# A change to a kernel

A Trainium2 kernel in Tile. Each change is traced through the code before it is run; then its result is given, and at the end why.

## The inputs

The reference program's inputs, by name, type and shape:

~~~text
L0_attn_X: float32 [1, 1024, 256]
L0_attn_ln_w: float32 [256]
L0_attn_ln_b: float32 [256]
L0_attn_W_in: float32 [256, 768]
L0_attn_W_out: float32 [256, 256]
L0_ffn_Wg: float32 [8, 256, 256]
L0_ffn_Wu: float32 [8, 256, 256]
L0_ffn_Wd: float32 [8, 256, 256]
L0_ffn_Ga: float32 [2, 256, 64]
L0_ffn_Gb: float32 [2, 64, 256]
L0_ffn_Ua: float32 [2, 256, 64]
L0_ffn_Ub: float32 [2, 64, 256]
L0_ffn_Da: float32 [2, 256, 64]
L0_ffn_Db: float32 [2, 64, 256]
L0_ffn_Wr: float32 [256, 8]
L0_ffn_temperature: float32 [1]
L1_attn_Wq: float32 [256, 2048]
L1_attn_Wk: float32 [256, 2048]
L1_attn_Wv: float32 [256, 2048]
L1_attn_Wb: float32 [256, 16]
L1_attn_bb: float32 [16]
L1_attn_Wg: float32 [256, 2048]
L1_attn_Wo: float32 [2048, 256]
L1_attn_qconv_w: float32 [2048, 4]
L1_attn_qconv_b: float32 [2048]
L1_attn_kconv_w: float32 [2048, 4]
L1_attn_kconv_b: float32 [2048]
L1_attn_qn_w: float32 [128]
L1_attn_qn_b: float32 [128]
L1_attn_kn_w: float32 [128]
L1_attn_kn_b: float32 [128]
L1_ffn_gate_weight: float32 [16, 256]
L1_ffn_gate_up_weights: float32 [16, 352, 256]
L1_ffn_down_weights: float32 [16, 256, 176]
L1_ffn_shared_gate_up: float32 [704, 256]
L1_ffn_shared_down: float32 [256, 352]
~~~

## The kernel

This version passes the check below. Parts that the changes do not touch are left out, as marked.

~~~python
import math
from contextlib import ExitStack
import concourse.bass as bass
import concourse.tile as tile
from concourse import mybir
from concourse.masks import make_identity
from concourse._compat import with_exitstack
F32, I32, U32 = mybir.dt.float32, mybir.dt.int32, mybir.dt.uint32
AF = mybir.ActivationFunctionType
ALU = mybir.AluOpType
AX = mybir.AxisListType
PSUM = bass.MemoryType.PSUM
P = 128
T = 1024
TT = T // P
HALF = 512
D = 256
KC = D // P
EPS = 1e-5
H = 16
DH = 16
SLOT = 32
ROT = DH // 2
DK = 128
HG = 2
E0, F0, R0, NL = 8, 256, 64, 2
E1, F1, TOP1 = 16, 176, 4
FS = 2 * F1
SP1 = 14
CP, CT = 112, 3
CAP = CP * CT
SLOTS = SP1 * T
SPARE = 16 * T
FD = FS + (E1 - SP1) * F1
FG1 = 4
UNITS = ((0, 2), (2, 2), (4, 4))
L1F = [(lo, min(FG1 * P, FD - lo)) for lo in range(0, FD, FG1 * P)]
FT = F1 - P
UP = 64
GW = 2 * P + UP + FT
SW = KC * GW + 2 * D
S3 = 3
XW, XID, XR = D, D + SP1, D + 16
G_CENTER = 1.0 / math.e
G_LOWER = 0.5 - math.log(4.0 / 3.0)
G_UPPER = 0.5
C_LNW, C_LNB, C_QCW, C_KCW, C_QCB, C_KCB, C_QNW, C_QNB, C_KNW, C_KNB, C_ALL = (
    0, 2, 4, 68, 132, 148, 164, 165, 166, 167, 168,
)
class Net:
    def __init__(self, ctx, tc, a, out):
        self.tc, self.nc, self.a, self.out = tc, tc.nc, a, out
        nc = self.nc
        self.const = ctx.enter_context(tc.tile_pool(name="const", bufs=1))
        self.keep = ctx.enter_context(tc.tile_pool(name="keep", bufs=1))
        self.wpool = ctx.enter_context(tc.tile_pool(name="wts", bufs=2))
        self.small = ctx.enter_context(tc.tile_pool(name="small", bufs=4))
        self.row = ctx.enter_context(tc.tile_pool(name="row", bufs=3))
        self.dram = ctx.enter_context(tc.tile_pool(name="dram", bufs=1, space=bass.MemoryType.DRAM))
        self.x = self.keep.tile([P, TT, D], F32, name="x")
        self.acc = self.keep.tile([P, TT, D], F32, name="acc")
        self.hT = self.keep.tile([P, KC, T], F32, name="hT")
        xin = a["x"].rearrange("(t p) d -> p t d", p=P)
        def load_x(i):
            nc.sync.dma_start(out=self.x[:, 2 * i : 2 * i + 2, :], in_=xin[:, 2 * i : 2 * i + 2, :])
        self.load_x = load_x
        self.cp = self.const.tile([P, C_ALL], F32, name="cp")
# ... lines 68 to 70 left out
        self.ident = self.const.tile([P, P], F32, name="ident")
        make_identity(nc, self.ident)
        self.nhalf = self.const.tile([P, TT], F32, name="nhalf")
        nc.gpsimd.memset(self.nhalf, -0.5)
        self.mv0 = self.const.tile([P, TT, 2], F32, name="mv0")
        self.mvs = self.const.tile([P, 3, TT, 2], F32, name="mvs")
        self.rss = self.const.tile([P, 3, TT], F32, name="rss")
        self.norms = [0] * (TT // 2)
        self.rs0 = self.const.tile([P, TT], F32, name="rs0")
# ... lines 80 to 84 left out
        with tc.tile_pool(name="late", reuse_waits="tile", bufs=1) as late:
            self.w_out = late.tile([P, KC, D], F32, name="w_out")
            self.oT = late.tile([P, H * SLOT // P, T], F32, name="oT")
            with tc.tile_pool(name="awts", reuse_waits="tile", bufs=1) as aw:
                self.w_in = aw.tile([P, KC, 3 * D], F32, name="w_in")
                self.rope = aw.tile([P, TT, 3, ROT], F32, name="rope")
                nc.sync.dma_start(out=self.w_in, in_=a["w_in"].rearrange("(k p) f -> p k f", p=P))
                nc.sync.dma_start(out=self.rope, in_=a["rope"].rearrange("(t p) j c -> p t j c", p=P))
                self.low = aw.tile([NL * R0, 6, D], F32, name="low")
                self.attention0()
            self.experts0()
        with tc.tile_pool(name="route", reuse_waits="tile", bufs=1) as self.route:
# ... lines 97 to 106 left out
        for _ in range(2):
# ... lines 108 to 112 left out
    def load_next(self, after=None):
# ... lines 114 to 117 left out
        w = self.wpool.tile([P, 3 * FG1 * D], F32, tag="w", name=f"w_{kind}_{g}")
        def put(at, n, *shape):
            v = w[:, at : at + n]
            if len(shape) == 2:
                return v.rearrange("p (a b) -> p a b", a=shape[0])
            return v.rearrange("p (a b c) -> p a b c", a=shape[0], b=shape[1])
# ... lines 124 to 162 left out
    def scales(self, srcs):
        nc = self.nc
        n = len(srcs)
        mv = self.small.tile([P, n, 2], F32, tag="mv", name="mv")
        for i, src in enumerate(srcs):
            st = self.small.tile([P, 6], F32, tag="st", name="st")
            nc.vector.bn_stats(st, src)
            nc.vector.bn_aggr(mv[:, i, :], st)
        ve, rs, nb = (self.small.tile([P, n], F32, tag=t, name=t) for t in ("ve", "rs", "nb"))
# ... lines 172 to 175 left out
    def pair(self, v, tp):
        return [v[:, 2 * tp + i, :] for i in range(2)]
    def pinned(self, ins):
        return self.tc.keep_in_program_order(ins)
    def turning(self, ps, tp, acc=None):
        nc, pinned = self.nc, self.pinned
        xs, accs = self.pair(self.x, tp), self.pair(self.acc, tp)
        def small(tag, *shape):
            return self.small.tile([P, 2, *shape], F32, tag=tag, name=tag)
        def stats(mv, i, src):
            st = self.small.tile([P, 6], F32, tag="st", name="st")
            pinned(nc.vector.bn_stats(st, src))
            pinned(nc.vector.bn_aggr(mv[:, i, :], st))
        def scale(mv, rs):
            ve = small("ve")
            pinned(nc.vector.tensor_scalar(ve, mv[:, :, 1], EPS, None, ALU.add))
            nc.gpsimd.tensor_tensor(rs, ve, self.nhalf[:, 0:2], ALU.pow)
        n = self.norms[tp]
# ... lines 194 to 202 left out
        yield
        mv2, rs2 = small("mv", 2), small("rs")
        for i, x in enumerate(xs):
            pinned(nc.vector.scalar_tensor_tensor(x, accs[i], rs[:, i : i + 1], x, ALU.mult, ALU.add))
            yield
            stats(mv2, i, x)
            yield
        scale(mv2, rs2)
        yield
        nb = small("nb")
        pinned(nc.vector.scalar_tensor_tensor(nb, mv2[:, :, 0], -1.0, rs2, ALU.mult, ALU.mult))
        yield
        if n == 2:
            h = self.hrow[:, 2 * tp : 2 * tp + 2, 0:D]
        else:
            h = self.row.tile([P, 2, D], F32, tag="h2", name="h")
        for i, x in enumerate(xs):
            nc.scalar.activation(
                h[:, i, :], x, AF.Identity, scale=rs2[:, i : i + 1], bias=nb[:, i : i + 1]
            )
        ps = (yield) or ps
        self.turn(ps, h, tp)
        yield
    SCALED, NORMED, PIECES = 5, 10, 12
    def turn(self, ps, h, tp):
        nc = self.nc
        pt = ps.tile([P, KC, 2, P], F32, tag="b1", name="pt")
        for i in range(2):
            for k in range(KC):
                nc.tensor.transpose(pt[:, k, i, :], h[:, i, k * P : (k + 1) * P], self.ident)
        nc.scalar.copy(
            self.hT[:, :, 2 * tp * P : (2 * tp + 2) * P], pt.rearrange("p k i t -> p k (i t)")
        )
    def turn_over(self, ps, tts):
        def take(t, n):
            for _ in range(n):
                next(t)
        t = self.turning(ps, tts[0] // 2)
        if tts[0] // 2 % 2 == 0:
            take(t, self.SCALED)
            self.first_pair = t
            return
        first = self.first_pair
        take(first, self.NORMED - self.SCALED)
        take(t, self.SCALED)
        take(first, self.PIECES - self.NORMED)
        take(t, self.PIECES - self.SCALED)
        for t in (first, t):
            self.todo.extend([None, None, lambda ps, t=t: t.send(ps)])
    def shifted(self):
        nc = self.nc
        lost = self.small.tile([P, 3, TT], F32, tag="lost", bufs=1, name="lost")
        shift = self.small.tile([P, TT], F32, tag="shift", bufs=1, name="shift")
        nc.gpsimd.tensor_tensor(lost, self.mvs[:, :, :, 0], self.rss, ALU.mult)
        nc.gpsimd.tensor_tensor(shift, lost[:, 0, :], lost[:, 1, :], ALU.add)
        nc.gpsimd.tensor_tensor(shift, shift, lost[:, 2, :], ALU.add)
        nc.gpsimd.tensor_scalar(shift, shift, -1.0, None, ALU.mult)
        for tt in range(TT):
            x = self.x[:, tt, :]
            self.pinned(nc.scalar.activation(x, x, AF.Identity, bias=shift[:, tt : tt + 1]))
    def catch_up(self, ps, n):
        while self.todo and n > 0:
            step = self.todo.pop(0)
            if step is not None:
                step(ps)
            n -= 1
    def turn_out(self, ps, tts):
        nc = self.nc
        rs, nb = self.scales([self.acc[:, tt, :] for tt in tts])
        outv = self.out.rearrange("(t p) d -> p t d", p=P)
        for i, tt in enumerate(tts):
            x, acc = self.x[:, tt, :], self.acc[:, tt, :]
            nc.scalar.activation(
                acc, acc, AF.Identity, scale=rs[:, i : i + 1], bias=nb[:, i : i + 1]
            )
            nc.vector.tensor_tensor(x, x, acc, ALU.add)
            nc.sync.dma_start(out=outv[:, tt, :], in_=x)
    def merged(self, ps):
        nc = self.nc
        views = self.loaded[0]
        for e in range(NL):
            r = slice(e * R0, (e + 1) * R0)
            for i in range(3):
                pl = ps.tile([P, KC, D], F32, tag="b1", name="pl")
# ... lines 287 to 294 left out
    def normed0(self, tts):
# ... lines 296 to 298 left out
        for i, tt in enumerate(tts):
            st = self.small.tile([P, 6], F32, tag="st", name="st")
            nc.vector.bn_stats(st, self.x[:, tt, :])
            nc.vector.bn_aggr(mv[:, i, :], st)
        ve, rsx = (self.small.tile([P, n], F32, tag=t, name=t) for t in ("ve0", "rsx0"))
# ... lines 304 to 306 left out
        for i, tt in enumerate(tts):
            xn = self.row0.tile([P, D], F32, tag="h", bufs=6, name="xn")
# ... lines 309 to 313 left out
    def normed_by_channel(self, tt, xn, ps):
        nc = self.nc
        pt = ps.tile([P, KC, P], F32, tag="b1", name="pt")
        for k in range(KC):
            nc.tensor.transpose(pt[:, k, :], xn[:, k * P : (k + 1) * P], self.ident)
        for k in range(KC):
            nc.scalar.activation(
                self.hT[:, k, tt * P : (tt + 1) * P], pt[:, k, :], AF.Identity,
                scale=self.cp[:, C_LNW + k : C_LNW + k + 1],
                bias=self.cp[:, C_LNB + k : C_LNB + k + 1],
            )
    def project0(self, tt, ps, qk, va, rotate):
        nc = self.nc
        pq = ps.tile([P, 2 * D], F32, tag="b1", name="pq")
        pv = ps.tile([P, D], F32, tag="b1", name="pv")
# ... lines 329 to 336 left out
        ra = self.row0.tile([P, 2 * H, ROT], F32, tag="ra", bufs=2, name="ra")
        rb = self.row0.tile([P, 2 * H, ROT], F32, tag="rb", bufs=2, name="rb")
# ... lines 339 to 343 left out
        if rotate is not nc.vector:
            turn = self.row0.tile([P, 2 * H, ROT], F32, tag="rc", bufs=2, name="rc")
# ... lines 346 to 352 left out
    def attention0(self):
        nc, tc = self.nc, self.tc
        G = P // SLOT
        NG = H // G
        QT = TT // 2
        with ExitStack() as ctx:
            self.row0 = ctx.enter_context(tc.tile_pool(name="a_row", reuse_waits="tile", bufs=2))
            big = ctx.enter_context(tc.tile_pool(name="a_big", reuse_waits="tile", bufs=1))
            qkp = ctx.enter_context(tc.tile_pool(name="a_qk", reuse_waits="tile", bufs=2))
            pp = ctx.enter_context(tc.tile_pool(name="a_p", reuse_waits="tile", bufs=6))
            ps = ctx.enter_context(tc.tile_pool(name="a_ps", reuse_waits="tile", bufs=7, space=PSUM))
            pso = ctx.enter_context(tc.tile_pool(name="a_pso", reuse_waits="tile", bufs=1, space=PSUM))
            qk = big.tile([P, TT, 2, H, SLOT], F32, name="qk")
            va = big.tile([P, TT, H, SLOT], F32, name="va")
            oT = self.oT
            kT = big.tile([P, NG, T], F32, name="kT")
# ... lines 369 to 373 left out
            def turned(dst, g, j, hf):
                pt = ps.tile([P, QT, P], F32, tag="b1", name="pt")
                for i in range(QT):
                    s = qk[:, hf * QT + i, j, g * G : (g + 1) * G, :].rearrange("p h c -> p (h c)")
                    nc.tensor.transpose(pt[:, i, :], s, self.ident)
                nc.scalar.copy(dst, pt.rearrange("p a b -> p (a b)"))
            def rows(j):
                return slice(j * SLOT, (j + 1) * SLOT)
            def half(hf):
                return slice(hf * HALF, (hf + 1) * HALF)
# ... lines 384 to 386 left out
            def unsigned(n):
                qh, g = steps[n]
                raws[n] = qkp.tile([P, HALF], F32, tag="qT", bufs=2, name=f"qT_{qh}_{g}")
                turned(raws[n], g, 0, qh)
            def signed(n):
                qh, g = steps[n]
                ready[qh, g] = qkp.tile([P, HALF], F32, tag="qTm", name=f"qTm_{qh}_{g}")
                turned(ready[qh, g], g, 0, qh)
            def largest(first):
# ... lines 396 to 398 left out
                for n, (qh, g) in enumerate(steps):
                    raw = raws.pop(n)
                    pm = self.small.tile([P, QT, G, 2], F32, tag="pm", bufs=2, name="pm")
                    for s, (kh, tt, pair) in enumerate(order):
                        if n == 0 and s == len(order) // 2:
                            turned(kT[:, 0, half(1)], 0, 1, 1)
                        scs = [ps.tile([P, HALF], F32, tag="b1", name="sc") for _ in range(2)]
# ... lines 406 to 435 left out
            def gather(n):
                while sums and n > 0:
                    if len(sums) > 1 and n > 1 and sums[0][0] is sums[1][0]:
                        sums.pop(0)
                        sums.pop(0)[0](slice(0, HALF))
                        n -= 2
                        continue
                    do, c = sums.pop(0)
                    if c is not None:
                        do(c)
                    n -= 1
            def attend(qh, g, alone):
                qm = ready.pop((qh, g))
                po = []
                def summed(st, pe):
                    def do(c):
                        if st == 0:
                            po.append(pso.tile([P, HALF], F32, tag="po", name="po"))
                        for j in range(G):
                            nc.tensor.matmul(
                                po[0][rows(j), c], va[:, st, g * G + j, :], pe[j // 2][:, j % 2, c],
                                start=(st == 0), stop=(st == TT - 1 and c.stop == HALF),
                            )
                        if st == TT - 1 and c.stop == HALF:
                            nc.scalar.copy(oT[:, g, half(qh)], po[0])
# ... lines 461 to 464 left out
                def score(sc, st, j):
                    nc.tensor.matmul(
                        sc, kT[rows(j), g, st * P : (st + 1) * P], qm[rows(j), :],
                        start=True, stop=True,
                    )
                scale = 1.0 / math.sqrt(DH)
                for st in range(TT):
                    pe = {}
                    pairs = list(reversed(range(G // 2)))
                    if alone():
                        scs = []
                        for pair in pairs:
                            pe[pair] = pp.tile([P, 2, HALF], F32, tag="pe", name="pe")
                            for i in range(2):
                                scs.append((pair, i, ps.tile([P, HALF], F32, tag="b1", name="sc")))
# ... lines 480 to 487 left out
                    for pair in pairs:
                        pe[pair] = pp.tile([P, 2, HALF], F32, tag="pe", name="pe")
                        for i in range(2):
                            sc = ps.tile([P, HALF], F32, tag="b1", name="sc")
# ... lines 492 to 500 left out
            def finished_slowly():
                for _ in range(6):
                    yield
                for tp in range(QT // 2):
                    cx = self.row.tile([P, 2, H, DH], F32, tag="h2", name="cx")
# ... lines 506 to 513 left out
                    def acc(i):
                        po = ps.tile([P, D], F32, tag="b1", name="po")
                        projected(2 * tp + i, cT[:, :, i, :], po)
# ... lines 517 to 519 left out
            def by_token(tt, dst, ps):
                pt = ps.tile([P, H, SLOT], F32, tag="b1", name="pt")
                for g in range(NG):
                    nc.tensor.transpose(
                        pt[:, g * G : (g + 1) * G, :].rearrange("p h c -> p (h c)"),
                        oT[:, g, tt * P : (tt + 1) * P], self.ident,
                    )
                rec = self.small.tile([P, H, 1], F32, tag="rec", name="rec")
                self.pinned(nc.vector.reciprocal(rec, pt[:, :, DH : DH + 1]))
                self.pinned(
                    nc.vector.tensor_tensor(dst, pt[:, :, 0:DH], rec.to_broadcast([P, H, DH]), ALU.mult)
                )
            def by_channel(cx, ps):
                cx = cx.rearrange("p i h c -> p i (h c)")
                pc = ps.tile([P, KC, 2, P], F32, tag="b1", name="pc")
                for i in range(2):
                    for k in range(KC):
                        nc.tensor.transpose(pc[:, k, i, :], cx[:, i, k * P : (k + 1) * P], self.ident)
                cT = self.row.tile([P, KC, 2, P], F32, tag="cT", bufs=2, name="cT")
                nc.scalar.copy(cT, pc)
                return cT
            def projected(tt, cT, po):
                for k in range(KC):
                    nc.tensor.matmul(
                        po, cT[:, k, :], self.w_out[:, k, :], start=(k == 0), stop=(k == KC - 1)
                    )
                self.pinned(
                    nc.vector.scalar_tensor_tensor(
                        self.acc[:, tt, :], self.x[:, tt, :], self.rs0[:, tt : tt + 1], po,
                        ALU.mult, ALU.add,
                    )
                )
            def finished(qh):
                tps = range(qh * QT // 2, (qh + 1) * QT // 2)
                cxs = {}
                def one(tp, i, ps):
                    if i == 0:
                        cxs[tp] = self.row.tile([P, 2, H, DH], F32, tag="h2", name="cx")
                    by_token(2 * tp + i, cxs[tp][:, i, :, :], ps)
                def two(tp, ps):
                    cxs[tp] = by_channel(cxs[tp], ps)
                def three(tp, ps):
                    cT = cxs.pop(tp)
                    po = ps.tile([P, 2, D], F32, tag="b1", name="po")
                    for i in range(2):
                        projected(2 * tp + i, cT[:, :, i, :], po[:, i, :])
                    self.turn_over(ps, [2 * tp, 2 * tp + 1])
# ... lines 567 to 579 left out
            def project(tt):
                if tt + 1 < TT:
                    self.normed_by_channel(*xns[tt + 1], ps)
                self.project0(tt, ps, qk, va, nc.vector if tt < 6 else nc.gpsimd)
# ... lines 584 to 586 left out
            def beside():
# ... lines 588 to 596 left out
                ve = self.small.tile([P, TT], F32, tag="ve1", bufs=1, name="ve1")
# ... lines 598 to 602 left out
            def pull():
                nonlocal pulled
                pulled += 1
                return next(ahead)
# ... lines 607 to 627 left out
            for _ in after:
                pass
            self.todo.extend(finished(1))
    def first_k(self, pool, sc, n, k):
        nc = self.nc
        sh = [P, TT, n]
        top = pool.tile([P, TT, 8], F32, name="top8")
        for tt in range(TT):
            nc.vector.max(top[:, tt, :], sc[:, tt, :])
        least = top[:, :, k - 1 : k].to_broadcast(sh)
        within = pool.tile(sh, F32, name="within")
        nc.gpsimd.memset(within, 1.0)
        nc.gpsimd.memset(within[:, :, 0:1], 0.0)
        gt, eq, nth = (pool.tile(sh, F32, name=s) for s in ("gt", "eq", "nth"))
        more = pool.tile([P, TT, 1], F32, name="more")
# ... lines 643 to 653 left out
    def by_token(self, pool, ps, w, n):
        nc = self.nc
        wT = pool.tile([n, T], F32, name="wT")
        for hf in range(2):
            pt = ps.tile([n, 4, P], F32, tag="b1", name="pt")
            for i in range(4):
                nc.tensor.transpose(pt[:, i, :], w[:, hf * 4 + i, :], self.ident)
            nc.scalar.copy(wT[:, hf * HALF : (hf + 1) * HALF], pt.rearrange("n a b -> n (a b)"))
        return wT
    def logits(self, ps, wr, n):
        nc = self.nc
        pl = ps.tile([P, TT, n], F32, tag="b1", name="pl")
        for tt in range(TT):
            for k in range(KC):
                nc.tensor.matmul(
                    pl[:, tt, :], self.hT[:, k, tt * P : (tt + 1) * P], wr[:, k, :],
                    start=(k == 0), stop=(k == KC - 1),
                )
        return pl
    def in_dram(self, name, w, n):
        d = self.dram.tile([n, T], F32, name=name)
        self.nc.sync.dma_start(out=d, in_=w)
        return d
    def gated(self, ps, tmp, wg, wu, mid, m, hf, part=None):
# ... lines 678 to 682 left out
        pg = ps.tile([m, n], F32, tag="b1", name="pg")
        pu = ps.tile([m, n], F32, tag="b1", name="pu")
# ... lines 685 to 687 left out
        sg = tmp.tile([m, n], F32, tag="sg", name="sg")
        nc.scalar.activation(sg, pg, AF.Silu)
        nc.vector.tensor_tensor(mid, sg, pu, ALU.mult)
    def down(self, ps, pieces, first, hf=None, then=None, more=None):
        nc = self.nc
        begin, end = (0, TT) if hf is None else (hf * TT // 2, (hf + 1) * TT // 2)
        units = [list(range(tt, tt + 2)) for tt in range(begin, end, 2)]
        for tts in units:
            po = ps.tile([P, len(tts), D], F32, tag="b1", name="po")
            for i, tt in enumerate(tts):
                at = tt - begin
                for n, (left, right) in enumerate(pieces):
                    nc.tensor.matmul(
                        po[:, i, :], left[:, at * P : (at + 1) * P], right,
                        start=(n == 0), stop=(n == len(pieces) - 1),
                    )
            dst = self.acc[:, tts[0] : tts[-1] + 1, :]
            if more is not None:
                nc.vector.tensor_tensor(dst, more[:, tts[0] : tts[-1] + 1, :], po, ALU.add)
            elif first:
                nc.scalar.copy(dst, po)
            else:
                nc.vector.tensor_tensor(dst, dst, po, ALU.add)
            if then is not None:
                then(ps, tts)
    def experts(self, ps, tmp, midp, groups, route, weigh, then):
        nc = self.nc
        def start(g, tiles, hf):
            mid = midp.tile([P, len(tiles), HALF], F32, tag="mid", name=f"mid_{g}_{hf}")
            return g, tiles, hf, mid
        def gates(half, some=slice(None)):
            g, tiles, hf, mid = half
            for i, (wg, wu, right, m, row) in list(enumerate(tiles))[some]:
                self.gated(ps, tmp, wg, wu, mid[0:m, i, :], m, hf)
                self.catch_up(ps, 2)
                if g > 1:
                    weight(half, i)
        def weight(half, i):
            g, tiles, hf, mid = half
            m, row = tiles[i][3:]
            w = weigh(row, m)
            if w is not None:
                v = mid[0:m, i, :]
                nc.vector.tensor_tensor(v, v, w[0:m, hf * HALF : (hf + 1) * HALF], ALU.mult)
        def down(*parts):
            pieces = [
                (mid[0:m, i, :], right)
                for _, tiles, _, mid in parts
                for i, (wg, wu, right, m, row) in enumerate(tiles)
            ]
            g, _, hf, _ = parts[-1]
            last = g == len(groups) - 1
            self.down(ps, pieces, g == 0, hf, then if last else None)
            if hf == 1:
                self.load_next()
        a, b = groups[0](), groups[1]()
        halves = {}
        for hf in range(2):
            for g, tiles in ((0, a), (1, b)):
                halves[g, hf] = start(g, tiles, hf)
                if (g, hf) == (1, 1):
                    gates(halves[g, hf], slice(0, -2))
                    next(route)
                    gates(halves[g, hf], slice(-2, None))
                else:
                    gates(halves[g, hf])
            self.catch_up(ps, len(self.todo))
            if hf == 0:
                next(route)
        for g in range(2):
            for hf in range(2):
# ... lines 759 to 779 left out
    def experts0(self):
        nc, tc, a = self.nc, self.tc, self.a
        with ExitStack() as ctx:
            one = ctx.enter_context(tc.tile_pool(name="b_one", reuse_waits="tile", bufs=1))
            midp = ctx.enter_context(tc.tile_pool(name="b_mid", reuse_waits="tile", bufs=4))
            tmp = ctx.enter_context(tc.tile_pool(name="b_tmp", reuse_waits="tile", bufs=3))
            wp = ctx.enter_context(tc.tile_pool(name="b_w", reuse_waits="tile", bufs=4))
            ps = ctx.enter_context(tc.tile_pool(name="b_ps", reuse_waits="tile", bufs=8, space=PSUM))
            wr = one.tile([P, KC, E0], F32, name="wr")
            nc.sync.dma_start(out=wr, in_=a["e0_wr"].rearrange("(k p) e -> p k e", p=P))
            temp = one.tile([P, 1], F32, name="temp")
            nc.sync.dma_start(out=temp, in_=a["e0_t"].partition_broadcast(P))
            spreads = {}
            def route():
                w = self.router0(one, ps, wr, temp)
                yield
                spreads["all"] = self.in_dram("w0", self.by_token(one, ps, w, E0), E0)
                yield
            def weigh(row, m):
                if row not in spreads:
                    t = wp.tile([P, T], F32, tag="w", name="w")
                    nc.sync.dma_start(out=t, in_=spreads["all"][row, :].partition_broadcast(P))
                    spreads[row] = t
                return spreads[row]
            def group(g):
                wg, wu, wd = self.loaded.pop(0)
                return [
                    (
                        lambda k, e=e, f=f: wg[:, e * KC + k, f * P : (f + 1) * P],
                        lambda k, e=e, f=f: wu[:, e * KC + k, f * P : (f + 1) * P],
                        wd[:, e * KC + f, :], P, 2 * g + e,
                    )
                    for e in range(2) for f in range(F0 // P)
                ]
            groups = [lambda g=g: group(g) for g in range(E0 // 2)]
            self.experts(ps, tmp, midp, groups, route(), weigh, self.turn_over)
    def router0(self, one, ps, wr, temp):
        nc = self.nc
        sh = [P, TT, E0]
        def new(name, shape=sh):
            return one.tile(shape, F32, name=name)
# ... lines 821 to 835 left out
        def normed(v, s):
            nc.vector.tensor_scalar(s, s, 1e-8, None, ALU.max)
            nc.vector.reciprocal(s, s)
            nc.vector.tensor_tensor(v, v, s.to_broadcast(sh), ALU.mult)
        def total(v, name):
            s = new(name, [P, TT, 1])
            nc.vector.tensor_reduce(s, v, AX.X, ALU.add)
            return s
# ... lines 844 to 848 left out
        some = new("some", [P, TT, 1])
# ... lines 850 to 855 left out
    def attention1(self):
        nc, tc, a = self.nc, self.tc, self.a
        C = P
        NC = T // C
        with ExitStack() as ctx:
            one = ctx.enter_context(tc.tile_pool(name="c_one", reuse_waits="tile", bufs=1))
            sp = ctx.enter_context(tc.tile_pool(name="c_st", reuse_waits="tile", bufs=9))
            ps = ctx.enter_context(tc.tile_pool(name="c_ps", reuse_waits="tile", bufs=4, space=PSUM))
            ps2 = ctx.enter_context(tc.tile_pool(name="c_ps2", reuse_waits="tile", bufs=2, space=PSUM))
            idr = one.tile([P, NC, C], F32, name="idr")
            nc.vector.tensor_copy(idr, self.ident.unsqueeze(1).to_broadcast([P, NC, C]))
            wb = one.tile([P, KC, H], F32, name="wb")
            nc.sync.dma_start(out=wb, in_=a["wb"].rearrange("(k p) h -> p k h", p=P))
            bb = one.tile([H, 1], F32, name="bb")
            nc.sync.dma_start(out=bb, in_=a["bb"].unsqueeze(1))
            btok = one.tile([P, NC, H], F32, name="btok")
            rows = self.dram.tile([2, H, T], F32, name="rows")
            two = ctx.enter_context(tc.tile_pool(name="c_two", reuse_waits="tile", bufs=2))
            beta, decay, begin, prod = (
                two.tile([H, NC, C], F32, tag=t, name=s)
                for t, s in (("y", "beta"), ("qg", "decay"), ("sn", "begin"), ("gate", "prod"))
            )
            def flat(v):
                return v.rearrange("h c t -> h (c t)")
            def shares(hf):
                c = slice(hf * HALF, (hf + 1) * HALF)
                pb = ps.tile([H, HALF], F32, tag="b1", name="pb")
                for k in range(KC):
                    nc.tensor.matmul(
                        pb, wb[:, k, :], self.hT[:, k, c], start=(k == 0), stop=(k == KC - 1)
                    )
                nc.scalar.activation(flat(beta)[:, c], pb, AF.Sigmoid, bias=bb)
            nc.gpsimd.memset(begin, 0.0)
            def decays(hf):
                n = slice(hf * NC // 2, (hf + 1) * NC // 2)
                pt = ps.tile([P, NC // 2, H], F32, tag="b1", name="pt")
# ... lines 892 to 904 left out
            def column(at):
                return self.cp[:, at : at + 1]
            def convolved(h, hh, w, cw, cb, nw, nb, z):
                px = ps2.tile([P, T], F32, tag="x2", name="px")
                y = two.tile([P, T], F32, tag="y", name="y")
                def taps(lo, hi):
                    nc.scalar.activation(
                        y[:, lo:hi], px[:, lo:hi], AF.Identity,
                        scale=column(cw + 4 * h + 3), bias=column(cb + h),
                    )
                    for j in range(1, 4):
                        at = max(lo, j)
                        nc.vector.scalar_tensor_tensor(
                            y[:, at:hi], px[:, at - j : hi - j], column(cw + 4 * h + 3 - j),
                            y[:, at:hi], ALU.mult, ALU.add,
                        )
# ... lines 921 to 936 left out
                st = self.small.tile([P, NC, 6], F32, tag="st8", name="st8")
                for hf in range(2):
                    pt = ps.tile([P, 4, P], F32, tag="b1", name="pt")
# ... lines 940 to 945 left out
                def new(name):
                    return self.small.tile([P, NC], F32, tag=name, name=name)
                d, mean, ve, rs, shift = (new(s) for s in ("d8", "mean8", "ve8", "rs8", "shift8"))
                nc.vector.tensor_tensor(d, st[:, :, 1], st[:, :, 4], ALU.subtract)
                nc.vector.scalar_tensor_tensor(mean, d, -0.5, st[:, :, 1], ALU.mult, ALU.add)
# ... lines 951 to 955 left out
                nc.gpsimd.tensor_tensor(rs, ve, self.nhalf, ALU.pow)
                nc.vector.scalar_tensor_tensor(shift, mean, -1.0, rs, ALU.mult, ALU.mult)
                yield
                sn = two.tile([P, NC, P], F32, tag="sn", name="sn")
                for n in range(NC):
                    nc.scalar.activation(
                        sn[:, n, :], pts[n // 4][:, n % 4, :], AF.Identity,
                        scale=rs[:, n : n + 1], bias=shift[:, n : n + 1],
                    )
                yield
                for hf in range(2):
                    pt = ps.tile([P, 4, P], F32, tag="b1", name="pt")
                    for i in range(4):
                        nc.tensor.transpose(pt[:, i, :], sn[:, hf * 4 + i, :], self.ident)
                    nc.scalar.activation(
                        z[:, hf * HALF : (hf + 1) * HALF], pt.rearrange("p a b -> p (a b)"),
                        AF.Identity, scale=column(nw), bias=column(nb),
                    )
                yield
            groups = {}
            def begin_group(g):
                wq, wk, wv, wg, wo = self.loaded.pop(0)
                og = two.tile([P, HG, T], F32, tag="og", name="og")
                vb = two.tile([P, NC, HG, DK], F32, tag="vb", name="vb")
                groups[g] = (wq, wk, wv, wg, wo, og, vb)
            def values(g):
                wv, vb = groups[g][2], groups[g][6]
                for n in range(0, NC, 2):
                    pv = ps.tile([P, 2, HG, DK], F32, tag="b1", name="pv")
# ... lines 985 to 998 left out
            def enter(h):
# ... lines 1000 to 1003 left out
                kn = two.tile([P, T], F32, tag="kn", name="kn")
                qn = two.tile([P, T], F32, tag="qn", name="qn")
                dec = two.tile([P, NC, C], F32, tag="dec", name="dec")
                spread = two.tile([P, 2, T], F32, tag="spread", name="spread")
                gate = two.tile([P, T], F32, tag="gate", name="gate")
# ... lines 1009 to 1012 left out
                def gated(hf):
                    c = slice(hf * HALF, (hf + 1) * HALF)
                    pg = ps.tile([P, HALF], F32, tag="b1", name="pg")
                    for k in range(KC):
                        nc.tensor.matmul(
                            pg, wg[:, k, hh * DK : (hh + 1) * DK], self.hT[:, k, c],
                            start=(k == 0), stop=(k == KC - 1),
                        )
                    nc.scalar.activation(gate[:, c], pg, AF.Silu)
# ... lines 1022 to 1064 left out
            def tok(n):
                return slice(n * C, (n + 1) * C)
            def attend(h):
# ... lines 1068 to 1070 left out
                qg = two.tile([P, T], F32, tag="qg", name="qg")
# ... lines 1072 to 1074 left out
                def chunks(hf):
                    return enumerate(range(hf * 4, hf * 4 + 4))
                def by_token(hf):
                    pk = ps.tile([P, 4, DK], F32, tag="b1", name="pk")
                    for i, n in chunks(hf):
                        nc.tensor.transpose(pk[:, i, :], kn[:, tok(n)], self.ident)
                    ke = kes[hf] = two.tile([P, 4, DK], F32, tag="ke", name="ke")
                    nc.vector.tensor_tensor(
                        ke, pk, dec[:, hf * 4 : hf * 4 + 4, C - 1 : C].to_broadcast([P, 4, DK]), ALU.mult
                    )
                def within(hf):
                    nonlocal state
                    psc = ps.tile([P, 4, C], F32, tag="b1", name="psc")
                    for i, n in chunks(hf):
                        nc.tensor.matmul(psc[:, i, :], kn[:, tok(n)], qn[:, tok(n)], start=True, stop=True)
                    pr = prs[hf] = two.tile([P, 4, C], F32, tag="pr", name="pr")
                    nc.vector.tensor_tensor(pr, psc, dec[:, hf * 4 : hf * 4 + 4, :], ALU.mult)
                    pkv = ps.tile([P, 4, DK], F32, tag="b1", name="pkv")
# ... lines 1093 to 1098 left out
                    for i, n in chunks(hf):
                        if n == NC - 1:
                            continue
                        new = sp.tile([P, DK], F32, tag="state", name="state")
# ... lines 1103 to 1110 left out
                def gathered(hf):
                    po = ps.tile([P, 4, C], F32, tag="b1", name="po")
# ... lines 1113 to 1125 left out
                if h == H - 1:
# ... lines 1127 to 1136 left out
                    sums = [ps2.tile([P, 2, HALF], F32, tag="x2", name="sums") for _ in range(2)]
# ... lines 1138 to 1164 left out
            for _ in enter(0):
                pass
            for h in range(H):
                ahead = enter(h + 1) if h + 1 < H else iter(())
                for _ in attend(h):
                    next(ahead, None)
                for _ in ahead:
                    pass
                if h >= 1:
                    self.empty(h - 1)
    def ways(self):
        nc = self.nc
        def new(name, *shape, dtype=F32):
            return self.route.tile([P, *shape], dtype, name=name)
# ... lines 1179 to 1182 left out
        self.slots = self.dram.tile([SLOTS, XR], F32, name="slots")
        self.sums = [self.dram.tile([T, D], F32, name=f"sums_{i}") for i in range(2)]
# ... lines 1185 to 1200 left out
        for tt in range(TT):
# ... lines 1202 to 1205 left out
    def slot_rows(self, e):
        return self.slots[e * T : e * T + CAP, :].rearrange("(i p) c -> p i c", p=CP)
    def empty(self, n):
        nc = self.nc
        if n < SP1:
            self.pinned(nc.sync.dma_start(out=self.slot_rows(n), in_=self.blank[0:CP, :, :]))
        if n < TT:
            for d in self.sums:
                self.pinned(nc.sync.dma_start(out=d[n * P : (n + 1) * P, :], in_=self.blank[:, 0, 0:D]))
    def experts1(self):
        nc, tc, a = self.nc, self.tc, self.a
        with ExitStack() as ctx:
            def pool(name, bufs, **more):
                return ctx.enter_context(tc.tile_pool(name=name, reuse_waits="tile", bufs=bufs, **more))
            one, midp, tmp, wp = pool("d_one", 1), pool("d_mid", 1), pool("d_tmp", 3), pool("d_w", 1)
            sw, xsp, tp_, sp, small = (
                pool("d_sw", 2), pool("d_xs", 3), pool("d_xt", 2), pool("d_s", 3), pool("d_small", 2)
            )
            mk = pool("d_mk", 4)
            ps = pool("d_ps", 8, space=PSUM)
            wr = one.tile([P, KC, E1], F32, name="wr")
            nc.sync.dma_start(out=wr, in_=a["e1_wrT"].rearrange("(k p) e -> p k e", p=P))
            rems = [one.tile([P, CAP], F32, name=f"rem_{i}") for i in range(3)]
# ... lines 1229 to 1231 left out
            def load(t):
                lo, n = t * S3, min(S3, SP1 - t * S3)
                w = sw.tile([P, S3, SW], F32, tag="sw", name=f"sw_{t}")
                nc.sync.dma_start(
                    out=w[:, 0:n, :], in_=a["e1_s"][lo : lo + n].rearrange("e p c -> p e c")
                )
                triples[t] = w
            def weights(e):
                w = triples[e // S3][:, e % S3, :]
                return (
                    w[:, 0 : KC * GW].rearrange("p (k f) -> p k f", k=KC),
                    w[:, KC * GW :].rearrange("p (f d) -> p f d", f=2),
                )
            def behind(ins, others):
                for name in others:
                    info = mybir.DependencyInfo(mybir.DependencyClass.Sync, mybir.DependencyReason.DATA)
                    tc.add_manual_dep(ins.ins, name, info, reason="the same rows")
            w = one.tile([P, TT, E1], F32, name="w")
            chosen = one.tile([P, TT, E1], F32, name="chosen")
            within = one.tile([P, TT, E1], F32, name="within")
            nc.gpsimd.memset(within, 1.0)
            nc.gpsimd.memset(within[:, :, 0:1], 0.0)
            place = one.tile([P, TT, TOP1], I32, name="place")
            counts = one.tile([P, len(UNITS), E1], F32, name="counts")
            def routed(u):
# ... lines 1257 to 1259 left out
                def new(name, *shape):
                    return small.tile([P, TT // 2, *shape], F32, tag=name, name=name)[:, 0:N]
                v, c = w[:, n, :], chosen[:, n, :]
                pl = ps.tile(sh, F32, tag="b1", name="pl")
# ... lines 1264 to 1300 left out
                pr = ps.tile(sh, F32, tag="b1", name="pr")
# ... lines 1302 to 1336 left out
            def crowded():
                pc = ps.tile([P, E1], F32, tag="b1", name="pc")
                for u in range(len(UNITS)):
                    nc.tensor.matmul(
                        pc, self.ones, counts[:, u, :], start=(u == 0), stop=(u == len(UNITS) - 1)
                    )
                most = one.tile([P, 1], F32, name="most")
                nc.vector.tensor_reduce(most, pc[:, 0:SP1], AX.X, ALU.max)
                over = one.tile([P, 1], I32, name="over")
                nc.vector.tensor_scalar(over, most, float(CAP), None, ALU.is_gt)
                return nc.values_load(
                    over[0:1, 0:1], min_val=0, max_val=1,
                    skip_runtime_bounds_check_because="the result of a comparison",
                )
            spread = {}
            def spreads():
                n = E1 - SP1
                wT = one.tile([n, T], F32, name="wT")
                for hf in range(2):
                    pt = ps.tile([n, 4, P], F32, tag="b1", name="pt")
# ... lines 1357 to 1360 left out
                for lo in range(FS // P * P, FD, P):
                    m = min(P, FD - lo)
                    t = wp.tile([P, T], F32, name=f"w_{lo}")
# ... lines 1364 to 1371 left out
            def group(g):
                gT, uT, dT = self.loaded.pop(0)
                begin, rows = L1F[g]
                for i in range(-(-rows // P)):
                    lo = begin + i * P
                    m = min(P, begin + rows - lo)
                    tiles.append((
                        lambda k, i=i, m=m: gT[:, k, i * P : i * P + m],
                        lambda k, i=i, m=m: uT[:, k, i * P : i * P + m],
                        dT[0:m, i, :], m, lo,
                    ))
            group(0)
            mids = [
                midp.tile([P, -(-FD // P), HALF], F32, name=f"mid_{hf}") for hf in range(2)
            ]
            def gates(i, hf, part=None):
                wg, wu, right, m, lo = tiles[i]
                self.gated(ps, tmp, wg, wu, mids[hf][0:m, i, :], m, hf, part)
# ... lines 1390 to 1403 left out
                gates(i, 0, late)
            self.catch_up(ps, len(self.todo))
            group(1)
            gates(FG1, 0)
            next(units[2])
            for i in range(FG1 + 1, len(tiles)):
                gates(i, 0)
            gates(0, 1)
            next(units[2])
            gates(1, 1)
            spreads()
            gates(2, 1)
            full = crowded()
            for i in range(3, len(tiles)):
                gates(i, 1)
            self.shifted()
            def weighted(hf):
                for i, (wg, wu, right, m, lo) in enumerate(tiles):
                    if lo in spread:
                        v = mids[hf][0:m, i, :]
                        nc.vector.tensor_tensor(
                            v, v, spread[lo][0:m, hf * HALF : (hf + 1) * HALF], ALU.mult
                        )
            def products(hf):
                return [(mids[hf][0:m, i, :], right) for i, (wg, wu, right, m, lo) in enumerate(tiles)]
            def silu_times(g, pg, pu, mid):
                nc.scalar.activation(g, pg, AF.Silu)
                nc.vector.tensor_tensor(mid, g, pu, ALU.mult)
            def gated(e, right, n, mid, rem):
                wg, _ = weights(e)
                outs = []
                for lo, m in ((0, P), (P, P), (2 * P, UP + FT)):
                    p = ps.tile([m, n], F32, tag="b1", name="pe")
# ... lines 1437 to 1441 left out
                g = sp.tile([P, 2, CAP], F32, tag="g", name="g")
# ... lines 1443 to 1445 left out
            def to_slots():
                rows, marks, turned, inner, added = {}, {}, {}, {}, {}
                def fetch(e):
                    rows[e] = xsp.tile([CP, CT, XR], F32, tag="xs", name="xs")
                    nc.sync.dma_start(out=rows[e], in_=self.slot_rows(e))
                def turn(e):
                    xT = turned[e] = tp_.tile([P, KC, CAP], F32, tag="xT", name="xT")
                    for k in range(KC):
                        pt = ps.tile([P, CAP], F32, tag="b1", name="pt")
# ... lines 1455 to 1463 left out
                    share = mk.tile([CP, CT, 1], F32, tag="share", name="share")
                    number = mk.tile([CP, CT, 1], I32, tag="number", name="number")
# ... lines 1466 to 1469 left out
                def middle(e):
                    mid = sp.tile([P, CAP], F32, tag="mid", name="mid")
                    inner[e] = mid, rems[e % 3]
                    xT = turned.pop(e)
                    gated(e, lambda k: xT[:, k, :], CAP, mid, rems[e % 3])
                def out(e):
                    share, number = marks.pop(e)
                    wd = weights(e)[1]
                    ys = sp.tile([CP, CT, D], F32, tag="ys", name="ys")
                    for lo in range(0, CT, 2):
                        n = min(2, CT - lo)
                        po = ps.tile([CP, n, D], F32, tag="b1", name="po")
                        for i in range(n):
                            c = slice((lo + i) * CP, (lo + i + 1) * CP)
                            for f in range(2):
                                nc.tensor.matmul(
                                    po[:, i, :], inner[e][f][:, c], wd[:, f, :],
                                    start=(f == 0), stop=(f == 1),
                                )
                        for i in range(n):
                            nc.scalar.activation(
                                ys[:, lo + i, :], po[:, i, :], AF.Copy,
                                scale=share[:, lo + i, :],
                            )
                    for i in range(CT):
                        sent = nc.gpsimd.indirect_dma_start(
                            out=self.sums[e % 2][:, :],
                            out_offset=bass.IndirectOffsetOnAxis(
                                ap=number[:, i, :].bitcast(U32), axis=0
                            ),
                            in_=ys[:, i, :], in_offset=None, bounds_check=T - 1,
                            oob_is_err=False, compute_op=ALU.add,
                        )
                        tc.declare_no_dep(
                            sent.ins, group=f"added_{e}", reason="an expert has a token once"
                        )
                        tc.add_to_no_dep_group(f"added_{e}", sent.ins)
                        behind(sent, added.get(e - 2, ()))
                        added.setdefault(e, []).append(sent.ins.name)
                fetch(0)
                load(0)
                fetch(1)
                fetch(2)
                load(1)
                turn(0)
                for e in range(SP1):
                    if e + 1 < SP1:
                        turn(e + 1)
                    if e + 3 < SP1:
                        fetch(e + 3)
                    middle(e)
                    if e > 0:
                        out(e - 1)
                    if e in (3, 4):
                        weighted(e - 3)
                    if e > 0 and e % S3 == 0 and (e // S3 + 1) * S3 < SP1:
                        load(e // S3 + 1)
                out(SP1 - 1)
                last = (SP1 - 1) % 2
                halves = [slice(hf * TT // 2, (hf + 1) * TT // 2) for hf in range(2)]
                pairs = [slice(tp * 2, tp * 2 + 2) for tp in range(TT // 2)]
                got = self.hT.rearrange("p k t -> p (k t)").rearrange("p (t d) -> p t d", d=D)
                other = self.hrow[:, :, 0:D]
                def fetched(dst, which, tts, e):
                    rows = slice(tts.start * P, tts.stop * P)
                    read = nc.sync.dma_start(
                        out=dst[:, tts, :],
                        in_=self.sums[which][rows, :].rearrange("(t p) d -> p t d", p=P),
                    )
                    behind(read, added[e])
                for tts in halves:
                    fetched(other, 1 - last, tts, SP1 - 2)
                for tts in pairs:
                    fetched(got, last, tts, SP1 - 1)
                def plus(dst, x, y):
                    nc.vector.tensor_tensor(dst, x, y, ALU.add)
                acc = self.acc
                self.down(ps, products(0), True, 0, None, other)
                for tts in pairs[:2]:
                    plus(acc[:, tts, :], acc[:, tts, :], got[:, tts, :])
                    self.turn_out(ps, [tts.start, tts.start + 1])
                for tts in pairs[2:]:
                    plus(other[:, tts, :], other[:, tts, :], got[:, tts, :])
                self.down(ps, products(1), True, 1, lambda ps, tts: self.turn_out(ps, tts), other)
            def to_all():
                for hf in range(2):
                    weighted(hf)
                    self.down(ps, products(hf), True, hf)
                for e in range(SP1):
                    if e % S3 == 0:
                        load(e // S3)
                    wd = weights(e)[1]
                    for q in range(TT // 2):
                        n = 2 * P
                        mid = sp.tile([P, CAP], F32, tag="mid", name="mid")
                        rem = rems[(TT // 2 * e + q) % 3]
                        gated(e, lambda k: self.hT[:, k, q * n : (q + 1) * n], n, mid[:, 0:n], rem)
                        for i in range(2):
                            tt = 2 * q + i
                            po = ps.tile([P, D], F32, tag="b1", name="po")
                            for f, left in enumerate((mid, rem)):
                                nc.tensor.matmul(
                                    po, left[:, i * P : (i + 1) * P], wd[:, f, :],
                                    start=(f == 0), stop=(f == 1),
                                )
                            acc = self.acc[:, tt, :]
                            nc.vector.scalar_tensor_tensor(
                                acc, po, self.hrow[:, tt, XW + e : XW + e + 1], acc, ALU.mult, ALU.add
                            )
                for tp in range(TT // 2):
                    self.turn_out(ps, [2 * tp, 2 * tp + 1])
# ... lines 1581 to 1585 left out
def sandwich_kernel(ctx: ExitStack, tc: tile.TileContext, a, out):
    Net(ctx, tc, a, out)
def _rope_table():
    import numpy as np
    f = np.float32
    inv = (f(1.0) / np.power(f(10000.0), np.arange(0, ROT, 2, dtype=f) / f(ROT))).astype(f)
    ang = (np.arange(T, dtype=f)[:, None] * inv[None, :]).astype(f)
    t = np.zeros((T, 3, ROT), f)
    t[:, 0, :] = np.repeat(np.cos(ang), 2, axis=-1)
    t[:, 1, : ROT // 2] = np.sin(ang)
    t[:, 2, : ROT // 2] = -np.sin(ang)
    return t
# ... lines 1598 to 1600 left out
    def swap(v):
        return v.transpose(0, 2, 1)
    def by_channel(v):
        return v.reshape(H, DK, -1).transpose(1, 0, 2).reshape(DK, -1)
# ... lines 1605 to 1617 left out
    slots = np.zeros((SP1, P, SW), f)
# ... lines 1619 to 1643 left out
def kernel(**inputs):
# ... lines 1645 to 1648 left out
    aps = {
        k: nc.dram_tensor(f"in_{k}", v.shape, mybir.dt.from_np(v.dtype), kind="ExternalInput").ap()
        for k, v in arrays.items()
    }
    out = nc.dram_tensor("out_y", (T, D), F32, kind="ExternalOutput").ap()
# ... lines 1654 to 1658 left out
~~~

## The check

Each version is built for the chip and then run in the instruction-level simulator with its race detector on. The run must end, and the outputs must be finite and agree with the reference within bounds. A version can fail by a data race, a semaphore race, a deadlock, NaN or inf, wrong values, a read of memory that it has not written, or a refusal by the build. The simulator fills memory that was never written with NaN and refuses most reads of bytes that still belong to an earlier tile. Tile gives a tile its slot at its first write; tiles of one tag take their slots in the order in which the code first writes them, while other ready work may be reordered; a deadlock over slots is found when the kernel is built. The race detector takes semaphore waits and drains, with what follows from them, as order. Queue order serves between TensorE's matmuls and transposes, except in the row-tile case below; on another engine it does not order a compute instruction's write after an earlier compute instruction's read, whatever the distance. It also counts as data races, when nothing orders them, two engines on one PSUM bank and 32-partition quadrant, reads included; two matmuls from different row tiles of one tiling mode into one bank and quadrant; and two Pool instructions in which different Q7 cores both read or both write the same 16 partitions, the cores being counted from each operand's start partition. A wait on an engine's compute instruction covers its earlier compute instructions. Most reads of SBUF or PSUM bytes last written under another tensor's name are refused, padding included.

## Change 1, to the kernel above

~~~diff
--- before.py
+++ after.py
@@ -259,7 +259,9 @@
         nc.gpsimd.tensor_scalar(shift, shift, -1.0, None, ALU.mult)
         for tt in range(TT):
             x = self.x[:, tt, :]
+            yield
             self.pinned(nc.scalar.activation(x, x, AF.Identity, bias=shift[:, tt : tt + 1]))
+        yield
     def catch_up(self, ps, n):
         while self.todo and n > 0:
             step = self.todo.pop(0)
@@ -1416,7 +1418,8 @@
             full = crowded()
             for i in range(3, len(tiles)):
                 gates(i, 1)
-            self.shifted()
+            shifting = self.shifted()
+            next(shifting)
             def weighted(hf):
                 for i, (wg, wu, right, m, lo) in enumerate(tiles):
                     if lo in spread:
@@ -1522,6 +1525,8 @@
                         out(e - 1)
                     if e in (3, 4):
                         weighted(e - 3)
+                    if e >= 3:
+                        next(shifting, None)
                     if e > 0 and e % S3 == 0 and (e // S3 + 1) * S3 < SP1:
                         load(e // S3 + 1)
                 out(SP1 - 1)
@@ -1552,6 +1557,8 @@
                     plus(other[:, tts, :], other[:, tts, :], got[:, tts, :])
                 self.down(ps, products(1), True, 1, lambda ps, tts: self.turn_out(ps, tts), other)
             def to_all():
+                for _ in self.shifted():
+                    pass
                 for hf in range(2):
                     weighted(hf)
                     self.down(ps, products(hf), True, hf)
~~~

### Trace

1. The hunks in order.
- Hunk 1: `shifted` becomes a generator, with a `yield` before each of the eight `activation(x, x, ...)` and one after the loop. It touches `lost` and `shift` (pool `small`, tags "lost" and "shift", `bufs=1` each) and `self.x`.
- Hunk 2: in `experts1`, `shifting = self.shifted(); next(shifting)` replaces the plain call.
- Hunk 3: in `to_slots`, `next(shifting, None)` for every `e >= 3`.
- Hunk 4: `to_all` opens by running a second `self.shifted()` to its end.
No PSUM tile, shape or explicit semaphore changes.

2. First `next(shifting)`. It traces `lost = self.small.tile(..., tag="lost", bufs=1)`, `shift = self.small.tile(..., tag="shift", bufs=1)` and the four GpSimd ops, then enters `tt = 0` and stops at the `yield`. Call these tiles lost#1 and shift#1. Both are written and take their single slots in the main body. No activation has been traced. lost#1's last reader, `tensor_tensor(shift, shift, lost[:, 2, :], ALU.add)`, is also in the main body, so lost#1 can be released there. shift#1 has its eight remaining readers still to come.

3. Does `to_slots` shift every token tile? `SP1 = 14`, so `e` runs 3 to 13, which is 11 calls. At `e = 3` the activation for `tt = 0` is traced, at `e = 6` that for `tt = 3`, at `e = 10` that for `tt = 7`, which stops at the final `yield`. At `e = 11` the generator ends, and the default `None` absorbs that, as it does at `e = 12` and `e = 13`. Eight activations, each once. The readers of `x` that need the shift are in `turn_out`, `tensor_tensor(x, x, acc, ALU.add)`, traced after `out(SP1 - 1)`, and Tile orders that read after the ScalarE write on the tile `x`. On this path the values match the old ones.

4. Neighbours on ScalarE. The activation for `tt = e - 3` follows the `AF.Copy` activations of `out(e - 1)` and precedes the work of the next trip's `turn` and `middle`. It is `pinned`. It waits only on shift#1 and on earlier accesses of `x`, all traced before `to_slots`. It holds no "b1" slot, so it adds no cycle with the PSUM pool. Operands are unchanged: SBUF `x`, a `[P, 1]` fp32 bias.

5. Does `to_all` shift twice? The second generator makes lost#2 and shift#2, repeats the GpSimd ops on `mvs` and `rss`, and traces eight activations. On that path the first generator traced none, provided only one of the two functions executes, so `x` is shifted once.

6. How are the two functions joined? Lines 1581 to 1585, which call them, are left out. The printed lines show `full = crowded()` returning `nc.values_load(over[0:1, 0:1], min_val=0, max_val=1, ...)`, a run-time value. The choice is therefore made on the chip, and both bodies are traced into the build. A Tile `If`/`Else` block is scheduled as one unit, not interleaved with instructions outside it.

7. Slot question for tag "shift": can shift#2 get a slot? There is one slot. shift#2's first write, `tensor_tensor(shift, lost[:, 0, :], lost[:, 1, :], ALU.add)`, sits inside the `to_all` branch and needs shift#1 released. shift#1's release depends on all its accessors, and these now include the eight activations inside the `to_slots` branch. Before the change every accessor of `shift` was in the main body and no second tile of the tag existed.
- If `to_all` is traced first, shift#2's write waits on readers in a branch placed after it, which cannot start before `to_all` ends: a cycle.
- If `to_slots` is traced first, shift#1 was allocated outside the conditional and is last read inside one arm. On the `to_all` path those readers never execute, so they cannot hand the slot over within that arm. The release can stand only after the whole conditional unit, while shift#2's write stands inside it. The write again waits for a slot that is freed only after the block containing it.
Either order leaves the tag one slot short, and a deadlock over slots is found at build.

8. Tag "lost": lost#1 is free before the branch (step 2), so lost#2 takes the slot. That closes. Space does not grow, since both tags keep `bufs=1`.

9. Weighing. The counts, values and ordering of `x` close at steps 3 to 5. The fault is shift#2, with `tag="shift", bufs=1`, allocated in one arm while shift#1 stays live into the other. It is structural, does not depend on which arm the data selects, and is met at build before any simulation. The uncertainty lies in the order of the arms in the unprinted lines and in where the release of shift#1 lands when `to_slots` comes first. The forecast is a slot deadlock reported when the kernel is built.

Verdict before the run: it deadlocks (chance of passing: 30 in 100).

### Result

The version deadlocked.

~~~text
DeadlockException: Deadlock detected!
Tile shift_9251 (needed by I-9253, InstTensorTensor from kernel.py::257) is waiting for a slot of tag 'shift' (without tag= or offset=, a tile's tag is its name) of pool 'small' (bufs=1); all of that tag's slots are held by shift_8334.
If the tiles on a line above must be live at the same time, raise bufs= for their tag or give some of them another tag.
  line 1661, in kernel: with tile.TileContext(nc) as tc:
~~~

## Trying a fix

Step 7 found this fault. shift_9251 is shift#2, whose first write I-9253 at line 257 waits; shift_8334 is shift#1, holding the only slot of tag 'shift' (bufs=1). The repair has to let both arms read shift#1, computed before the branch, with a fresh activation generator for each.

~~~diff
--- before.py
+++ after.py
@@ -258,9 +258,11 @@
         nc.gpsimd.tensor_tensor(shift, shift, lost[:, 2, :], ALU.add)
         nc.gpsimd.tensor_scalar(shift, shift, -1.0, None, ALU.mult)
+        return shift
+    def shift_by(self, shift):
+        nc = self.nc
         for tt in range(TT):
             x = self.x[:, tt, :]
+            self.pinned(nc.scalar.activation(x, x, AF.Identity, bias=shift[:, tt : tt + 1]))
             yield
-            self.pinned(nc.scalar.activation(x, x, AF.Identity, bias=shift[:, tt : tt + 1]))
-        yield
     def catch_up(self, ps, n):
         while self.todo and n > 0:
@@ -1419,6 +1421,6 @@
             for i in range(3, len(tiles)):
                 gates(i, 1)
-            shifting = self.shifted()
-            next(shifting)
+            moved_by = self.shifted()
+            shifting = self.shift_by(moved_by)
             def weighted(hf):
                 for i, (wg, wu, right, m, lo) in enumerate(tiles):
@@ -1558,5 +1560,5 @@
                 self.down(ps, products(1), True, 1, lambda ps, tts: self.turn_out(ps, tts), other)
             def to_all():
-                for _ in self.shifted():
+                for _ in self.shift_by(moved_by):
                     pass
                 for hf in range(2):
~~~

Tags "lost" and "shift" now get one tile each, so no write inside an arm waits for a slot. In to_slots the calls at e = 3 to 10 trace the eight activations; to_all traces its own eight, whichever arm comes first. Space is unchanged, and the four GpSimd operations stay in the main body. The remaining risk is a second fault in how the pinned activations inside the arms are scheduled, which the deadlock hid. Chance of passing: 87 in 100.

The patched version passed the check.

The run confirms that one `shift` tile, read by both arms, builds and passes the check; the patched version was not run on a chip. The patch cures the fault for the check and gives up nothing of the change: the eight activations still follow trips `e` 3 to 10. The result does not show which arm the simulated data took, so the activations of the other arm may have been built only. None of the three hunks was tested alone.

## Why change 1 failed

The rule comes from the check and the message: a tile takes its slot at its first write, and with `bufs=1` the next tile of the tag waits until the earlier one is released. Before the change, one call of `self.shifted()` made one tile and traced its eight readers at once, ahead of both paths, so no second tile of the tag existed. After it, `to_all` makes a second `shift` tile, while the first tile's eight readers stand in `to_slots`.

The exception comes from `with tile.TileContext(nc) as tc:`, where the build orders the instructions.

On a chip. The build stops while the instructions are being ordered, so no program exists and nothing reaches a chip.

The trace in hindsight. Step 7 decided it, and the counts of step 3 hold: 11 calls, eight activations for `e` 3 to 10. The failing run settles the doubt of step 9 for the arm order that the code has; the message does not state that order, and the other order was not run. It names only tag 'shift', consistent with step 8 on "lost". Step 6 inferred the conditional, whose own lines are left out, from the printed `nc.values_load`.

To carry over. When a helper that allocates a tagged tile with `bufs=1` becomes a generator or is called a second time, list where each tile's last reader is traced and check that it precedes the next tile's first write. When the earlier tile is written before a run-time branch and the two lie in different arms of it, an earlier place in the code is not shown to be enough: let both arms read one tile written before the branch, as the patch does, or give the second tile a slot of its own.
